# A change to a kernel

A Trainium2 kernel in raw Bass. Each change is traced through the code before it is run; then its result is given, and at the end why.

## The inputs

The reference program's inputs, by name, type and shape:

~~~text
L0_attn_x: float32 [32, 256, 128]
L0_attn_qkv_w: float32 [128, 384]
L0_attn_qkv_b: float32 [384]
L0_attn_rq_w: float32 [128, 32]
L0_attn_rq_b: float32 [32]
L0_attn_rkv_w: float32 [128, 64]
L0_attn_rkv_b: float32 [64]
L0_attn_rout_w: float32 [32, 128]
L0_attn_rout_b: float32 [128]
L0_attn_out_w: float32 [128, 128]
L0_attn_out_b: float32 [128]
L0_attn_gl_w: float32 [8, 1]
L0_attn_gr_w: float32 [8, 1]
L0_ffn_weight: float32 [128, 128]
L0_ffn_ln_gamma: float32 [128]
L0_ffn_ln_beta: float32 [128]
L1_attn_W_qkv: float32 [128, 384]
L1_attn_b_qkv: float32 [384]
L1_attn_W_out: float32 [128, 128]
L1_attn_b_out: float32 [128]
L1_attn_w_sur: float32 [128]
L1_attn_b_sur: float32 []
L1_attn_threshold: float32 []
L1_ffn_w1_w: float32 [512, 128]
L1_ffn_w1_s: float32 [512]
L1_ffn_w2_w: float32 [512, 128]
L1_ffn_w2_s: float32 [512]
L1_ffn_h1_w: float32 [512, 512]
L1_ffn_h1_s: float32 [512]
L1_ffn_h2_w: float32 [512, 512]
L1_ffn_h2_s: float32 [512]
L1_ffn_w3_w: float32 [128, 512]
L1_ffn_w3_s: float32 [128]
~~~

## The kernel

This version passes the check below. Parts that the changes do not touch are left out, as marked.

~~~python
from contextlib import ExitStack
import numpy as np
import concourse.bass as bass
from concourse import mybir
F32 = mybir.dt.float32
BF16 = mybir.dt.bfloat16
I32 = mybir.dt.int32
ALU = mybir.AluOpType
ACT = mybir.ActivationFunctionType
AX_X = mybir.AxisListType.X
P = 128
NB, T, D = 32, 256, 128
BLK = T // P
# ... lines 14 to 17 left out
HID = 512
HC = HID // P
BANK = 512
# ... lines 21 to 25 left out
LN_EPS, FFN_LN_EPS, FFN_EPS, QB = 1e-5, 1e-3, 1e-5, 128.0
MIN_COSH = float(np.float32(1.0 + 1e-7))
PRE = 8
PRE_CHUNKS = NB * T // (P * PRE)
SCOLS = H * T + H * P
UNIT = 2 * BANK
UNITS = SCOLS // UNIT
def shape_constants():
# ... lines 34 to 39 left out
    first = own | ((q == 0) & (k == 0))
# ... lines 41 to 71 left out
class Sequence:
    def __init__(self, t, lag):
        self.t, self.lag = t, lag
    def index(self):
        return self.t - self.lag
class Signal:
    def __init__(self, sem, per=1, step=1, start=0):
        self.sem, self.per, self.step, self.start = sem, per, step, start
    def at(self, s, n=None):
        n = self.per if n is None else n
        each = self.per * self.step
        return s.t * each + (n * self.step + self.start - s.lag * each)
class Phase:
    def __init__(self, t0, trips, stages):
        self.t0, self.trips, self.stages = t0, trips, stages
# ... lines 87 to 94 left out
class Run:
    def __init__(self, phase, t):
        self.phase, self.t = phase, t
        self.first, self.middle, self.last, self.end, self.out = (Sequence(t, LAG[n]) if n in phase.stages else None for n in LAG)
    def before(self):
        if self.phase.trips > 1:
            return Run(self.phase, self.t - 1)
        return next(Run(p, self.t - 1) for p in PHASES if p.t0 <= self.t - 1 < p.t0 + p.trips)
class Buffer:
    def __init__(self, ap, uses, full, free):
        self.ap, self.uses, self.full, self.free = ap, uses, full, free
    def use(self, run, name):
        before = 0
        for ph in PHASES:
            names = [n for stage, n in self.uses if stage in ph.stages]
            if ph is run.phase:
# ... lines 111 to 116 stand in the diff
    def wait_free(self, pe):
        pe.wait_ge(self.free, self.count + 1)
    def wait_full(self, eng):
# ... lines 120 to 126 stand in the diff
    ctx = ExitStack()
    with ctx:
        def sb(name, shape, dt=F32):
            return ctx.enter_context(nc.sbuf_tensor(name, list(shape), dt))
# ... lines 131 to 133 left out
        def sig(name, per=1, step=1, start=0):
            s = Signal(sem(name), per, step, start)
            if start:
                ahead.append(s)
            return s
# ... lines 139 to 154 left out
        w_sur, b_sur, thresh = sb("w_sur", [P, D]), sb("b_sur", [P, 1]), sb("thresh", [P, 1])
        w1t, w2t = sb("w1t", [P, HID]), sb("w2t", [P, HID])
        h1t, h2t = sb("h1t", [P, HC, HID]), sb("h2t", [P, HC, HID])
        s1, s2, g1, g2 = (sb(n, [P, HC]) for n in ("s1", "s2", "g1", "g2"))
        w3t = sb("w3t", [P, HC, D])
        mhalf = sb("mhalf", [P, 2 * PRE])
        minus1 = sb("minus1", [P, 1])
        ksign = sb("ksign", [P, BLK * 2 * H])
        zc, zs = sb("zc", [P, SCOLS]), sb("zs", [P, SCOLS])
# ... lines 164 to 172 left out
        thr, nthr = sb("thr", [P, 1]), sb("nthr", [P, 1])
# ... lines 174 to 177 left out
        st, mv = sb("st", [P, BLK, 6]), sb("mv", [P, BLK, 2])
        ve, rs = sb("ve", [P, BLK]), sb("rs", [P, BLK])
        ve2, rs2 = sb("ve2", [P, BLK]), sb("rs2", [P, BLK])
        xn, xf = sb("xn", [P, BLK, D]), sb("xf", [P, BLK, D])
        xn_t, xa_t, xq_t = sb("xn_t", [P, T]), sb("xa_t", [P, T]), sb("xq_t", [P, T])
        pooled = sb("pooled", [P, 2, NLAT])
        qk_t, resid = sb("qk_t", [P, 2 * T]), sb("resid", [P, 2 * T])
        parts = sb("parts", [P, 3, 2 * T], BF16)
# ... lines 186 to 203 left out
        mixed, out_t = gr, sb("out_t", [P, T])
        x1 = sb("x1", [P, BLK, D])
# ... lines 206 to 220 stand in the diff
        y1 = local
        hid1, hid2, hid3 = (sb(n, [P, HC, T]) for n in ("hid1", "hid2", "hid3"))
        xatt, xold = sb("xatt", [P, BLK, D]), sb("xold", [P, BLK, D])
        scr = nc.dram_tensor("scr", [2, 2, P, len(SLOTS), T], BF16, kind="Internal").ap()
        pu = ctx.enter_context(nc.psum_tensor("pu", [P, 2, UNIT], F32))
        pav = ctx.enter_context(nc.psum_tensor("pav", [P, 2 * BANK], F32))
        pm = ctx.enter_context(nc.psum_tensor("pm", [P, 2, BANK], F32))
# ... lines 228 to 241 stand in the diff
        score_banks = buffer("unit0", pu[:, 0, :], UNIT_USES[0]) | buffer("unit1", pu[:, 1, :], UNIT_USES[1]) | buffer("av", pav[:, :], AV_USES)
        misc_banks = buffer("misc0", pm[:, 0, :], MISC_USES[0]) | buffer("misc1", pm[:, 1, :], MISC_USES[1])
        unit = avuse = lambda run, n: score_banks[n].use(run, n)
        misc = lambda run, n: misc_banks[n].use(run, n)
# ... lines 246 to 250 left out
        cols_ready, all_ready = sem("cols_ready"), sem("all_ready")
        weights_ready = sem("weights_ready")
# ... lines 253 to 259 stand in the diff
        parts_ready = [sig("parts_ready0"), sig("parts_ready1")]
        scr_written = [sig("scr_written0", 6, 16), sig("scr_written1", 6, 16)]
        stacked = [sig("stacked0", 3, 16, start=1), sig("stacked1", 3, 16, start=1)]
        rq_ready, rk_ready, rv_ready = sig("rq_ready"), sig("rk_ready"), sig("rv_ready")
        nmax_ready = [sig("nmax_ready0"), sig("nmax_ready1")]
        masked0 = sig("masked0", UNITS + 1)
        gsum_ready, glog_ready, gexp_ready, gate_ready = (sig(n) for n in ("gsum_ready", "glog_ready", "gexp_ready", "gate_ready"))
# ... lines 267 to 278 stand in the diff
        sil_ready = sig("sil_ready", HC)
# ... lines 280 to 286 stand in the diff
            def __call__(self, ins, after=None):
                self.n += 1
# ... lines 289 to 292 left out
            def end(self):
# ... lines 294 to 297 left out
        def apart(eng):
            eng.sem_inc(passed, 1)
# ... lines 300 to 337 left out
        def _(sp):
# ... lines 339 to 346 left out
            def stack(layer, s, run):
# ... lines 348 to 357 left out
                sp.wait_ge(scr_written[layer].sem, scr_written[layer].at(s))
                apart(sp)
                if layer == 0 and run.middle is not None:
                    unit(run, f"exp{UNITS - 1}").wait_full(sp)
                    apart(sp)
                if layer == 1 and run.last is not None:
                    unit(run, f"cosh{UNITS - 1}").wait_full(sp)
                    apart(sp)
                half = P // 2
                for e in range(2):
                    sp.dma_start(q_st[layer][e * half:(e + 1) * half, :, e, :],
                                 scr[layer, 0].rearrange("(p e d) s t -> e (d s) p t", e=2, d=HD)[e]).then_inc(stacked[layer].sem, 16)
                sp.dma_start(k_st[layer][:], scr[layer, 1].rearrange("(p r) s t -> (r s) p t", p=HP)).then_inc(stacked[layer].sem, 16)
            def load_x(i):
                sp.dma_start(x[:], x_seq[bass.ds(i, 1)].rearrange("o p k d -> p (o k) d")).then_inc(x_in.sem, 16)
            def iteration(run):
# ... lines 374 to 389 stand in the diff
            load_x(0)
            phases(sp, iteration)
            sp.wait_ge(out_done.sem, out_done.at(Sequence(NB - 1, 0)))
        @block.vector
        def _(dve):
# ... lines 395 to 420 left out
                def link(ins, after=None):
                    nonlocal links
                    links += 1
                    ins.then_inc(pre_link, 1)
                    dve.wait_ge(pre_link, c * PRE_LINKS + links)
                    if after:
                        after(dve)
# ... lines 428 to 465 left out
            V.tensor_scalar(w_qs[:], wr, beta[:], None, ALU.mult).then_inc(weights_ready, 1)
            def moments(dst_st, dst_mv, dst_ve, src, eps, ready, link):
                for k in range(BLK):
                    last = V.bn_stats(dst_st[:, k, :], src[:, k, :])
                link(last, apart)
                for k in range(BLK):
                    last = V.bn_aggr(dst_mv[:, k, :], dst_st[:, k, :])
                link(last)
                V.tensor_scalar(dst_ve[:], dst_mv[:, :, 1], eps, None, ALU.add).then_inc(ready.sem, 1)
            def normed(dst, src, mvs, rstd, ready, s):
                dve.wait_ge(ready.sem, ready.at(s))
# ... lines 477 to 487 stand in the diff
                total, rec = rsum, rrec
                link(V.tensor_scalar(total[:].unsqueeze(2), t[:, :, HD:HD + 1], 0.5, None, ALU.max))
# ... lines 490 to 493 left out
                V.tensor_tensor(dst[:].rearrange("p k (h d) -> p (k h) d", d=HD), t[:, :, 0:HD],
                                bc(rec[:].unsqueeze(2), [P, BLK * H, HD]), ALU.mult).then_inc(use.free, 1)
            def heads_reduced(u, n, blocks, op, negate):
                heads, width = (8, P) if n < 2 else (4, T)
                h = 8 * n if n < 2 else 4 * (n - 2)
# ... lines 499 to 506 stand in the diff
                V.tensor_copy(pooled[:, 1, :], pooled[:, 0, :]).then_inc(pooled_ready.sem, 1)
            def latent_projections(run, f):
                u = misc(run, "rqkv")
                u.wait_full(dve)
                V.tensor_scalar(rq_t[:], u.ap[0:LD, 0:T], b_rq[:], None, ALU.add).then_inc(rq_ready.sem, 1)
# ... lines 512 to 515 left out
                V.tensor_tensor(rk_m[:], bc(rk_t[:].unsqueeze(1), [LD, LH, NLAT]), bc(lat_rows[:].unsqueeze(2), [LD, LH, NLAT]), ALU.mult).then_inc(rk_ready.sem, 1)
                V.tensor_tensor(rv_st[:, :, 0:LD], bc(rv[:].unsqueeze(1), [P, LH // 2, LD]), lat_cols[:], ALU.mult).then_inc(rv_ready.sem, 1)
            def values0(run, f):
                u = misc(run, "v")
                u.wait_full(dve)
                V.tensor_tensor(v_st[0][:, :, :, 0:HD], u.ap[:, 0:T].rearrange("p (k h d) -> p k h d", k=BLK, d=HD),
                                bc(b_v0[:].rearrange("p (h d) -> p h d", d=HD).unsqueeze(1), [P, BLK, H, HD]), ALU.add).then_inc(u.free, 1)
# ... lines 523 to 534 left out
            def latent_norm(run, link):
# ... lines 536 to 540 left out
                V.tensor_tensor(lat[:].rearrange("p k (h d) -> p k h d", h=LH), t[:, :, 0:LD].rearrange("p k (h d) -> p k h d", h=LH),
                                bc(lrec[:].unsqueeze(3), [P, BLK, LH, LD // LH]), ALU.mult).then_inc(u.free, 1)
            def remote_bias(run):
                u = misc(run, "rem")
                u.wait_full(dve)
                V.tensor_tensor(remote[:], u.ap[:, 0:T].rearrange("p (k d) -> p k d", k=BLK), bc(b_rout[:].unsqueeze(1), [P, BLK, D]), ALU.add).then_inc(u.free, 1)
            def gate_logits(m):
                dve.wait_ge(gsum_ready.sem, gsum_ready.at(m))
                V.tensor_reduce(out=glog[:], in_=gl[:].rearrange("p k (h d) -> p (k h) d", d=HD), axis=AX_X, op=ALU.add).then_inc(glog_ready.sem, 1)
            def gate_sigmoid(m):
                dve.wait_ge(gexp_ready.sem, gexp_ready.at(m))
                V.tensor_scalar(gate[:], gexp[:], 0.5, 0.5, ALU.mult, ALU.add).then_inc(gate_ready.sem, 1)
            def layer0_out(run, m):
                u = misc(run, "y0")
                u.wait_full(dve)
                if run.last:
                    dve.wait_ge(x1res_ready.sem, x1res_ready.at(run.last))
# ... lines 558 to 565 stand in the diff
                if run.last:
                    dve.wait_ge(v1_ready.sem, v1_ready.at(run.last))
                for k, name in enumerate(("qkv1a", "qkv1b")):
# ... lines 569 to 571 left out
                    V.tensor_tensor(u_qk[:, k, :], u.ap[:, 0:2 * D], b_qk1[:], ALU.add).then_inc(u.free, 1)
# ... lines 573 to 575 left out
                link(V.tensor_reduce(out=mink[:], in_=sq[:, :, 1:HD], axis=AX_X, op=ALU.add))
                link(V.tensor_tensor(mink[:], mink[:], sq[:, :, 0], ALU.subtract))
                V.tensor_scalar(mink[:], mink[:], 1e-8, None, ALU.max).then_inc(mink_ready.sem, 1)
            def sinh_series(m, link):
# ... lines 580 to 589 stand in the diff
                link(V.tensor_tensor(sfac[:], epos[:], eneg[:], ALU.subtract))
                link(V.scalar_tensor_tensor(sfac[:], sfac[:], 0.5, rnom[:], ALU.mult, ALU.mult), apart)
                link(V.copy_predicated(sfac[:], small[:].bitcast(I32), poly[:]))
                link(V.tensor_tensor(sfac[:], sfac[:], ksign[:], ALU.mult))
                e3 = emb[:].rearrange("p k (h d) -> p (k h) d", d=HD)
                link(V.tensor_tensor(e3, u_qk[:].rearrange("p k (h d) -> p (k h) d", d=HD), bc(sfac[:].unsqueeze(2), [P, NV, HD]), ALU.mult))
                V.tensor_scalar(e3[:, :, 0:1], ctime[:].unsqueeze(2), 0.5, None, ALU.mult).then_inc(emb_ready.sem, 1)
# ... lines 597 to 601 left out
            def silu_product(run, l, c):
                u = misc(run, f"f1_{c}")
                dve.wait_ge(sil_ready.sem, sil_ready.at(l, c + 1))
                V.scalar_tensor_tensor(hid1[:, c, :], u.ap[:, T:2 * T], s2[:, c:c + 1], hid1[:, c, :], ALU.mult, ALU.mult).then_inc(u.free, 1)
            def clamp_minima(run):
                unit(run, f"min{UNITS - 1}").wait_drained(dve)
                V.tensor_scalar(zmin[:], zmin[:], MIN_COSH, None, ALU.max).then_inc(zmin_ready.sem, 1)
            def clamp_cosh(run, n):
                u = unit(run, f"cosh{n}")
                u.wait_full(dve)
                V.tensor_scalar(zc[:, n * UNIT:(n + 1) * UNIT], u.ap, MIN_COSH, None, ALU.max).then_inc(u.free, 1)
            def sum_minima(l):
                dve.wait_ge(zsr_ready.sem, zsr_ready.at(l))
                V.tensor_tensor(zmin[:], zmin[:], zsr[:], ALU.add).then_inc(zsum_ready.sem, 1)
# ... lines 616 to 622 stand in the diff
                link(V.scalar_tensor_tensor(nmax[1][:], z3, -1.0, z3, ALU.mult, ALU.mult))
                link(V.tensor_copy(nmax2[1][:, :, 0:H], nmax[1][:]))
                V.tensor_tensor(nmax2[1][:, :, MLO:MLO + H], nmax[1][:], nmax2[1][:, :, 0:H], ALU.subtract).then_inc(nmax_ready[1].sem, 1)
            def shift(run, l, n):
                c = slice(n * UNIT, (n + 1) * UNIT)
                dve.wait_ge(sq_done[n % 2].sem, sq_done[n % 2].at(l, n // 2 + 1))
                u = unit(run, f"sub{n}")
                u.wait_full(dve)
                V.tensor_tensor(zc[:, c], zs[:, c], u.ap, ALU.add).then_inc(u.free, 1)
            def hidden(run, name, dst, g, a):
                u = misc(run, f"{name}_{a}")
                u.wait_full(dve)
                for c in range(2):
                    o = 2 * a + c
                    last = V.tensor_scalar(dst[:, o, :], u.ap[:, c * T:(c + 1) * T], g[:, o:o + 1], None, ALU.mult)
                last.then_inc(u.free, 1)
            def attention_out(run, e):
# ... lines 640 to 643 left out
                V.tensor_tensor(xatt[:], u.ap[:, 0:T].rearrange("p (k d) -> p k d", k=BLK), x1res[:], ALU.add).then_inc(u.free, 1)
            def output(run, o):
                u = misc(run, "yffn")
                dve.wait_ge(xold_ready.sem, xold_ready.at(o))
                u.wait_full(dve)
                V.tensor_tensor(xold[:], u.ap[:, 0:T].rearrange("p (k d) -> p k d", k=BLK), xold[:], ALU.add).then_inc(u.free, 1)
            def iteration(run):
# ... lines 651 to 654 left out
                for n in range(UNITS):
                    if m:
                        heads_reduced(unit(run, f"max{n}"), n, nblocks, ALU.max, True)
                    if f and n == 1:
                        dve.wait_ge(x_in.sem, x_in.at(f))
# ... lines 660 to 671 stand in the diff
                    if e and n == 1:
                        head_norm(1, avuse(run, "avT1"), y1, link[E], spike)
# ... lines 674 to 681 left out
                for n in range(UNITS):
                    if l:
                        clamp_cosh(run, n)
                    if m and n == 2:
# ... lines 686 to 757 stand in the diff
                for one in link.values():
                    one.end()
            phases(dve, iteration)
        @block.gpsimd
        def _(pool):
            G = nc.gpsimd
            RMAX, RADD = bass.bass_isa.ReduceOp.max, bass.bass_isa.ReduceOp.add
            pool.wait_ge(cols_ready, 1)
            G.partition_all_reduce(wall[:], wcol[:], P, RADD).then_inc(all_ready, 1)
            with pool.Fori(0, 2 * PRE_CHUNKS) as c:
                pool.wait_ge(pre_var, c + 1)
                G.tensor_tensor(prs[:], pve[:], mhalf[:, 0:PRE], ALU.pow).then_inc(pre_rstd, 1)
            pool.wait_ge(cols_ready, 2)
            G.partition_all_reduce(gall[:], gcol[:], P, RMAX).then_inc(all_ready, 1)
            d4 = lambda a: a[:].rearrange("p k (h d) -> p (k h) d", d=HD)
# ... lines 773 to 778 stand in the diff
                c = prob0[:, n * UNIT:(n + 1) * UNIT]
                if n < 4:
                    t = c.rearrange("p (h q) -> p h q", q=T)
                    G.affine_select(out=t[:, :, 0:P], in_=t[:, :, 0:P], compare_op=ALU.is_gt, fill=0.0, base=0,
# ... lines 783 to 789 left out
            def window_edge(m):
                pool.wait_ge(masked0.sem, masked0.at(m, UNITS))
# ... lines 792 to 810 left out
            def square_cosh(run, l, n):
                c = slice(n * UNIT, (n + 1) * UNIT)
                unit(run, f"cosh{n}").wait_drained(pool)
                G.tensor_tensor(zs[:, c], zc[:, c], zc[:, c], ALU.mult).then_inc(squared[1].sem, 1)
            def causal(l, n):
                pool.wait_ge(exp1_done.sem, exp1_done.at(l, n + 1))
                apart(pool)
                c = prob1[:, n * UNIT:(n + 1) * UNIT]
                t = c.rearrange("p (h q) -> p h q", q=T)[:, :, 0:P] if n < 4 else c.rearrange("p (h q) -> p h q", q=P)
                G.affine_select(out=t, in_=t, compare_op=ALU.is_ge, fill=0.0, base=0, pattern=[[0, 4 if n < 4 else 8], [1, P]],
                                channel_multiplier=-1).then_inc(masked1.sem, 1)
            def iteration(run):
                f, m, l, e, o = run.first, run.middle, run.last, run.end, run.out
                link = links_of(pool, pool_link, run)
                if o:
                    pool.wait_ge(out_done.sem, out_done.at(o, 0))
                    apart(pool)
# ... lines 828 to 834 stand in the diff
                    apart(pool)
                    G.tensor_copy(v_st[1][:, :, :, 0:HD], v_new[:].rearrange("p k (h d) -> p k h d", d=HD)).then_inc(v1_ready.sem, 1)
# ... lines 837 to 842 stand in the diff
                    if l and n in SQUARED_BY_POOL:
# ... lines 844 to 856 stand in the diff
                    square(l, 1)
# ... lines 858 to 865 stand in the diff
        @block.scalar
        def _(act):
# ... lines 868 to 870 left out
            def transposes0(run, f):
# ... lines 872 to 874 left out
                act.wait_ge(xq_ready.sem, xq_ready.at(f, 0))
                S.activation(xa_t[:], u.ap[:, T:2 * T], ACT.Identity, bias=bet_col[:], scale=gam_col[:]).then_inc(u.free, 1)
            def hi_part(layer, other, s):
                if other:
                    act.wait_ge(scr_written[1 - layer].sem, scr_written[1 - layer].at(other))
                S.activation(parts[:, 0, :], qk_t[:], ACT.Copy).then_inc(hi_ready[layer].sem, 1)
# ... lines 881 to 923 left out
            def silu(run, l, c):
                u = misc(run, f"f1_{c}")
                u.wait_full(act)
                S.activation(hid1[:, c, :], u.ap[:, 0:T], ACT.Silu, scale=s1[:, c:c + 1]).then_inc(sil_ready.sem, 1)
            def gelu(layer, done):
                flat = layer[:].rearrange("p c t -> p (c t)")
                S.activation(flat, flat, ACT.Gelu).then_inc(done.sem, 1)
            def square_cosh(run, n):
                c = slice(n * UNIT, (n + 1) * UNIT)
                unit(run, f"cosh{n}").wait_drained(act)
                S.activation(zs[:, c], zc[:, c], ACT.Square).then_inc(squared[0].sem, 1)
            def minima_root(l, link):
                act.wait_ge(zmin_ready.sem, zmin_ready.at(l))
                link(S.activation(zsq[:], zmin[:], ACT.Square))
# ... lines 938 to 953 stand in the diff
                act.wait_ge(ln_done.sem, ln_done.at(l, n + 1))
                S.activation(zs[:, c], zs[:, c], ACT.Square).then_inc(sq_done[0].sem, 1)
            def weights1(run, n):
                c = slice(n * UNIT, (n + 1) * UNIT)
                unit(run, f"sub{n}").wait_drained(act)
                S.activation(prob1[:, c], zc[:, c], ACT.Exp, scale=-SCALE).then_inc(exp1_done.sem, 1)
# ... lines 960 to 965 stand in the diff
                    u = misc(run, "mT")
# ... lines 967 to 1002 left out
                    silu(run, l, 3)
# ... lines 1004 to 1017 stand in the diff
                    log(l, 0)
                    square_log(l, 0)
                    u = misc(run, "mT1")
# ... lines 1021 to 1049 left out
        def _(pe):
# ... lines 1051 to 1098 left out
            def attended_t(use_t, layer):
                use_t.wait_free(pe)
                for k in range(BLK):
                    for v in range(4):
                        last = PE.transpose(use_t.ap[:, k * BANK + v * P:k * BANK + (v + 1) * P], o_t[:, v, k * P:(k + 1) * P], ident[:])
                last.then_inc(use_t.full, 1)
# ... lines 1105 to 1180 left out
            def layer0_out(run, m):
# ... lines 1182 to 1200 left out
            def feed1(run, c):
                u = misc(run, f"f1_{c}")
                u.wait_free(pe)
                PE.matmul(u.ap[:, 0:T], w1t[:, c * P:(c + 1) * P], xn1_t[:], start=True, stop=True)
                PE.matmul(u.ap[:, T:2 * T], w2t[:, c * P:(c + 1) * P], xn1_t[:], start=True, stop=True).then_inc(u.full, 1)
            def feed(run, name, a, w, src):
                u = misc(run, f"{name}_{a}")
                u.wait_free(pe)
                for c in range(2):
                    o = 2 * a + c
                    for k in range(HC):
                        last = PE.matmul(u.ap[:, c * T:(c + 1) * T], w[:, k, o * P:(o + 1) * P], src[:, k, :], start=(k == 0), stop=(k == HC - 1))
                last.then_inc(u.full, 1)
            def feed_out(run):
                u = misc(run, "yffn")
                u.wait_free(pe)
                for k in range(BLK):
                    c = slice(k * P, (k + 1) * P)
                    for n in range(HC):
                        last = PE.matmul(u.ap[:, c], hid3[:, n, c], w3t[:, n, :], start=(n == 0), stop=(n == HC - 1))
                last.then_inc(u.full, 1)
# ... lines 1222 to 1224 left out
            def output(run):
                misc(run, "yT").wait_drained(pe)
                u = misc(run, "y1")
                u.wait_free(pe)
                for k in range(BLK):
                    c = slice(k * P, (k + 1) * P)
                    last = PE.matmul(u.ap[:, c], out_t[:, c], w_out1[:], start=True, stop=True)
                last.then_inc(u.full, 1)
            def iteration(run):
# ... lines 1234 to 1236 left out
                shifts = lambda *units: [scores_by_key(unit(run, f"sub{n}"), 1, n, False, True) for n in units if l]
# ... lines 1238 to 1272 left out
                for n in range(UNITS):
# ... lines 1274 to 1280 left out
                        latent_tokens(run)
                    if m and n == 5:
# ... lines 1283 to 1327 stand in the diff
       "L0_attn_rout_b", "L0_attn_out_w", "L0_attn_out_b", "L0_attn_gl_w", "L0_attn_gr_w", "L0_ffn_weight", "L0_ffn_ln_gamma",
       "L0_ffn_ln_beta", "L1_attn_W_qkv", "L1_attn_b_qkv", "L1_attn_W_out", "L1_attn_b_out", "L1_attn_w_sur", "L1_attn_b_sur",
# ... lines 1330 to 1349 left out
~~~

## The check

Each version is built for the chip and then run in the instruction-level simulator with its race detector on. The run must end, and the outputs must be finite and agree with the reference within bounds. A version can fail by a data race, a semaphore race, a deadlock, NaN or inf, wrong values, a read of memory that it has not written, or a refusal by the build. The simulator fills memory that was never written with NaN and refuses most reads of bytes that still belong to an earlier tile.

## Change 1, to the kernel above

~~~diff
--- before.py
+++ after.py
@@ -111,6 +111,8 @@
                 break
             before += ph.trips * len(names)
         return Use(self, run.t * len(names) + (before + names.index(name) - run.phase.t0 * len(names)))
+def nth(n, units):
+    return sum((k in units) == (n in units) for k in range(n + 1))
 class Use:
     def __init__(self, buffer, count):
         self.ap, self.full, self.free, self.count = buffer.ap, buffer.full, buffer.free, count
@@ -120,7 +122,7 @@
         eng.wait_ge(self.full, self.count + 1)
     def wait_drained(self, eng):
         eng.wait_ge(self.free, self.count + 2)
-DVE_LINKS = {"first": 7, "middle": 29, "last": 4, "end": 3}
+DVE_LINKS = {"first": 3, "middle": 25, "last": 4, "end": 3}
 def bc(ap, shape):
     return ap.to_broadcast(list(shape))
 def build(nc, A, out):
@@ -206,15 +208,15 @@
         st1, mv1 = sb("st1", [P, BLK, 6]), sb("mv1", [P, BLK, 2])
         ve1, rs1 = sb("ve1", [P, BLK]), sb("rs1", [P, BLK])
         xn1 = sb("xn1", [P, BLK, D])
-        xs1 = resid[:, 0:BLK * D].rearrange("p (k d) -> p k d", k=BLK)
+        emb = sb("emb", [P, BLK, 2 * D])
+        xs1 = emb[:, 0, :].rearrange("p (k d) -> p k d", k=BLK)
         imp, eimp = sb("imp", [P, BLK]), sb("eimp", [P, BLK])
         xn1_t = sb("xn1_t", [P, T])
-        u_qk, u_sq = sb("u_qk", [P, BLK, 2 * D]), resid[:].rearrange("p (k d) -> p k d", k=BLK)
+        u_qk, u_sq = sb("u_qk", [P, BLK, 2 * D]), emb[:]
         v_new = sb("v_new", [P, BLK, D])
         NV = BLK * 2 * H
         mink, lnw, nom, rnom, epos, eneg = (sb(n, [P, NV]) for n in ("mink", "lnw", "nom", "rnom", "epos", "eneg"))
         ctime, sfac, wsmall, poly, small = (sb(n, [P, NV]) for n in ("ctime", "sfac", "wsmall", "poly", "small"))
-        emb = sb("emb", [P, BLK, 2 * D])
         x1res, spike = sb("x1res", [P, BLK, D]), sb("spike", [P, BLK])
         zmin, zsq, zsr, zd = (sb(n, [P, BLK * H]) for n in ("zmin", "zsq", "zsr", "zd"))
         prob1 = zs
@@ -228,14 +230,14 @@
         F, M, L, E, O = "first", "middle", "last", "end", "out"
         MAX, MIN, EXP, COSH, SUB = ([f"{n}{u}" for u in range(UNITS)] for n in ("max", "min", "exp", "cosh", "sub"))
         uses = lambda stage, names: [(stage, n) for n in names]
-        UNIT_USES = [uses(M, MAX[0::2]) + uses(L, MIN[0::2]) + uses(M, EXP[0::2]) + uses(L, SUB[0::3]),
-                     uses(M, MAX[1::2]) + uses(L, MIN[1::2]) + uses(L, COSH) + uses(L, SUB[1::3])]
+        PAIRS = [use for u in range(UNITS) for use in ((M, EXP[u]), (L, COSH[u]))]
+        UNIT_USES = [uses(M, MAX[0::2]) + uses(L, MIN[0::2]) + PAIRS[0::3] + uses(L, SUB[0::3]),
+                     uses(M, MAX[1::2]) + uses(L, MIN[1::2]) + PAIRS[1::3] + uses(L, SUB[1::3])]
         MISC_ORDER = [(M, "lmax"), (M, "mT"), (F, "xT"), (E, "yT"), (F, "qk"), (E, "y1"), (M, "lexp"), (M, "lo"), (M, "loT"), (M, "latT"),
-                      (M, "rem"), (E, "f2_0"), (E, "f2_1"), (L, "f1_0"), (L, "f1_1"), (L, "f1_2"), (L, "f1_3"), (M, "mixT"), (M, "y0"),
-                      (F, "rqkv"), (F, "v"), (L, "mT1"), (M, "x1T"), (M, "qkv1a"), (M, "qkv1b"), (O, "yffn"), (E, "f3_0"), (M, "embT"),
-                      (E, "f3_1")]
+                      (M, "rem"), (O, "yffn"), (F, "rqkv"), (F, "v"), (L, "f1_0"), (L, "f1_1"), (E, "f3_0"), (L, "f1_2"), (L, "f1_3"), (M, "mixT"),
+                      (M, "y0"), (E, "f3_1"), (L, "mT1"), (M, "x1T"), (M, "qkv1a"), (M, "qkv1b"), (L, "f2_0"), (M, "embT"), (L, "f2_1")]
         MISC_USES = [MISC_ORDER[0::2], MISC_ORDER[1::2]]
-        AV_USES = uses(E, ["av1", "avT1"]) + uses(M, EXP[1::2]) + uses(M, ["av0", "avT0"]) + uses(L, SUB[2::3])
+        AV_USES = uses(E, ["av1", "avT1"]) + PAIRS[2::3] + uses(M, ["av0", "avT0"]) + uses(L, SUB[2::3])
         def buffer(name, ap, users):
             one = Buffer(ap, users, sem(name + "_full"), sig(name + "_free", start=1).sem)
             return {n: one for _, n in users}
@@ -253,7 +255,7 @@
         pre_link = sem("pre_link")
         x_in = sig("x_in", 1, 16)
         var0, rstd0, var0b, rstd0b = sig("var0"), sig("rstd0"), sig("var0b"), sig("rstd0b")
-        xn_ready, xres_ready, xf_ready = sig("xn_ready", start=1), sig("xres_ready", start=1), sig("xf_ready")
+        xn_ready, xres_ready, xf_ready = sig("xn_ready"), sig("xres_ready"), sig("xf_ready")
         xq_ready = sig("xq_ready", start=1)
         pooled_ready = sig("pooled_ready")
         hi_ready = [sig("hi_ready0"), sig("hi_ready1")]
@@ -267,12 +269,14 @@
         mixed_ready = sig("mixed_ready")
         var1, rstd1, xn1_ready, x1res_ready = sig("var1"), sig("rstd1"), sig("xn1_ready"), sig("x1res_ready")
         imp_ready, eimp_ready = sig("imp_ready"), sig("eimp_ready")
+        xs1_ready = sig("xs1_ready")
         mink_ready, exps_ready, emb_ready = (sig(n) for n in ("mink_ready", "exps_ready", "emb_ready"))
         v1_ready, spike_ready = sig("v1_ready"), sig("spike_ready")
         zmin_ready, zsr_ready, zsum_ready, zln_ready = (sig(n) for n in ("zmin_ready", "zsr_ready", "zsum_ready", "zln_ready"))
-        sqrt_done, sum_done, ln_done, exp1_done, masked1 = (
-            sig(n, UNITS) for n in ("sqrt_done", "sum_done", "ln_done", "exp1_done", "masked1"))
-        SQUARED_BY_POOL = (1, 4)
+        sqrt_done, ln_done, exp1_done, masked1 = (
+            sig(n, UNITS) for n in ("sqrt_done", "ln_done", "exp1_done", "masked1"))
+        SQUARED_BY_POOL, SUMMED_BY_POOL = (1, 4), (1, 3)
+        sum_done = [sig("sum_done_dve", UNITS - len(SUMMED_BY_POOL)), sig("sum_done_pool", len(SUMMED_BY_POOL))]
         squared = [sig("squared_act", UNITS - len(SQUARED_BY_POOL)), sig("squared_pool", len(SQUARED_BY_POOL))]
         hid2_ready, hid3_ready, xold_ready = sig("hid2_ready"), sig("hid3_ready"), sig("xold_ready")
         sq_done = [sig(f"sq_done{k}", UNITS // 2) for k in range(2)]
@@ -280,7 +284,7 @@
         out_done = sig("out_done", 1, 16, start=1)
         dve_link = {F: sig("dve_first", DVE_LINKS[F]), M: sig("dve_middle", DVE_LINKS[M]), L: sig("dve_last", DVE_LINKS[L]), E: sig("dve_end", DVE_LINKS[E])}
         act_link = {M: sig("act_middle", 2), L: sig("act_last", 1)}
-        pool_link = {M: sig("pool_middle", 3)}
+        pool_link = {F: sig("pool_first", 5), M: sig("pool_middle", 3)}
         class Links:
             def __init__(self, eng, counter, seq):
                 self.eng, self.counter, self.seq, self.n = eng, counter, seq, 0
@@ -374,16 +378,16 @@
                 f, m, o = run.first, run.middle, run.out
                 if f:
                     stack(0, f, run)
-                    if run.phase.trips > 1 or run.t + 1 < NB:
-                        sp.wait_ge(xn_ready.sem, xn_ready.at(f))
-                        apart(sp)
-                        sp.wait_ge(xres_ready.sem, xres_ready.at(f))
-                        apart(sp)
-                        load_x(f.index() + 1)
                 if o:
                     misc(run, "yffn").wait_drained(sp)
                     apart(sp)
                     sp.dma_start(out_seq[bass.ds(o.index(), 1)].rearrange("o p k d -> p (o k) d"), xold[:]).then_inc(out_done.sem, 16)
+                if f and (run.phase.trips > 1 or run.t + 1 < NB):
+                    sp.wait_ge(xn_ready.sem, xn_ready.at(f))
+                    apart(sp)
+                    sp.wait_ge(xres_ready.sem, xres_ready.at(f))
+                    apart(sp)
+                    load_x(f.index() + 1)
                 if m:
                     stack(1, m, run)
             sp.wait_ge(zeros_set, 2)
@@ -477,11 +481,11 @@
                 for k in range(BLK):
                     last = V.tensor_scalar(dst[:, k, :], src[:, k, :], mvs[:, k, 0:1], rstd[:, k:k + 1], ALU.subtract, ALU.mult)
                 return last
-            def split(layer, s, link):
-                dve.wait_ge(hi_ready[layer].sem, hi_ready[layer].at(s))
+            def split1(m, link):
+                dve.wait_ge(hi_ready[1].sem, hi_ready[1].at(m))
                 link(V.tensor_tensor(resid[:], qk_t[:], parts[:, 0, :], ALU.subtract))
                 link(V.tensor_copy(parts[:, 1, :], resid[:]))
-                V.tensor_tensor(parts[:, 2, :], resid[:], parts[:, 1, :], ALU.subtract).then_inc(parts_ready[layer].sem, 1)
+                V.tensor_tensor(parts[:, 2, :], resid[:], parts[:, 1, :], ALU.subtract).then_inc(parts_ready[1].sem, 1)
             def head_norm(layer, use, dst, link, extra=None):
                 use.wait_full(dve)
                 t = use.ap.rearrange("p (n c) -> p n c", c=32)
@@ -499,8 +503,12 @@
                 dst = blocks[0 if n < 2 else 1][:, h:h + heads]
                 u.wait_full(dve)
                 V.tensor_reduce(out=dst, in_=u.ap.rearrange("p (h k) -> p h k", k=width), axis=AX_X, op=op, negate=negate).then_inc(u.free, 1)
-            def clip_input(f):
-                V.tensor_scalar(xq_t[:], xa_t[:], thr[:], nthr[:], ALU.min, ALU.max).then_inc(xq_ready.sem, 1)
+            def normed_again(f):
+                dve.wait_ge(xn_ready.sem, xn_ready.at(f))
+                dve.wait_ge(rstd0b.sem, rstd0b.at(f))
+                for k in range(BLK):
+                    last = V.tensor_scalar(xf[:, k, :], xn[:, k, :], rs2[:, k:k + 1], None, ALU.mult)
+                last.then_inc(xf_ready.sem, 1)
             def pool_tokens(run, f, link):
                 misc(run, "xT").wait_drained(dve)
                 link(V.tensor_reduce(out=pooled[:, 0, :], in_=xn_t[:].rearrange("p (l c) -> p l c", c=POOL), axis=AX_X, op=ALU.add))
@@ -558,8 +566,7 @@
                 V.tensor_tensor(x1[:], u.ap[:, 0:T].rearrange("p (k d) -> p k d", k=BLK), xres[:], ALU.add).then_inc(u.free, 1)
                 u.wait_drained(dve)
             def importance(m, link):
-                dve.wait_ge(parts_ready[1].sem, parts_ready[1].at(m))
-                link(V.tensor_tensor(xs1, xn1[:], bc(w_sur[:].unsqueeze(1), [P, BLK, D]), ALU.mult))
+                dve.wait_ge(xs1_ready.sem, xs1_ready.at(m))
                 link(V.tensor_reduce(out=imp[:], in_=xs1, axis=AX_X, op=ALU.add))
                 V.tensor_scalar(imp[:], imp[:], b_sur[:], None, ALU.add).then_inc(imp_ready.sem, 1)
             def projections1(run, m, link):
@@ -580,10 +587,11 @@
                 dve.wait_ge(mink_ready.sem, mink_ready.at(m))
                 V.tensor_scalar(small[:].bitcast(I32), mink[:], 1.0, None, ALU.is_le)
                 link(V.tensor_scalar(wsmall[:], mink[:], 1.0, None, ALU.min))
-                link(V.tensor_scalar(poly[:], wsmall[:], 1.0 / 110, 1.0, ALU.mult, ALU.add))
-                for d in (72, 42, 20, 6):
-                    link(V.scalar_tensor_tensor(poly[:], poly[:], 1.0 / d, wsmall[:], ALU.mult, ALU.mult))
-                    link(V.tensor_scalar(poly[:], poly[:], 1.0, None, ALU.add))
+                coefficients = [1.0 / np.prod(np.arange(2, 2 * k + 2, dtype=np.float64)) for k in (5, 4, 3, 2, 1)]
+                link(V.tensor_scalar(poly[:], wsmall[:], float(coefficients[0]), None, ALU.mult))
+                for c in coefficients[1:]:
+                    link(V.scalar_tensor_tensor(poly[:], poly[:], float(c), wsmall[:], ALU.add, ALU.mult))
+                link(V.tensor_scalar(poly[:], poly[:], 1.0, None, ALU.add))
             def embedding(m, link):
                 dve.wait_ge(exps_ready.sem, exps_ready.at(m))
                 V.tensor_tensor(ctime[:], epos[:], eneg[:], ALU.add)
@@ -616,7 +624,7 @@
             def sum_cosh(l, n):
                 c = slice(n * UNIT, (n + 1) * UNIT)
                 dve.wait_ge(sqrt_done.sem, sqrt_done.at(l, n + 1))
-                V.tensor_tensor(zc[:, c], zc[:, c], zs[:, c], ALU.add).then_inc(sum_done.sem, 1)
+                V.tensor_tensor(zc[:, c], zc[:, c], zs[:, c], ALU.add).then_inc(sum_done[0].sem, 1)
             def least_squares(l, link):
                 dve.wait_ge(zln_ready.sem, zln_ready.at(l))
                 z3 = zd[:].rearrange("p (k h) -> p k h", k=BLK)
@@ -660,12 +668,10 @@
                         moments(st, mv, ve, x, LN_EPS, var0, link[F])
                     if f and n == 3:
                         normed(xn, x, mv, rs, rstd0, f).then_inc(xn_ready.sem, 1)
-                        dve.wait_ge(xn_ready.sem, xn_ready.at(f))
-                        moments(st, mv, ve2, xn, FFN_LN_EPS, var0b, link[F])
                 if m:
                     latent_maxima(run, m, link[M])
                 if f:
-                    normed(xf, xn, mv, rs2, rstd0b, f).then_inc(xf_ready.sem, 1)
+                    normed_again(f)
                 for n in range(UNITS):
                     if l:
                         heads_reduced(unit(run, f"min{n}"), n, zblocks, ALU.min, False)
@@ -686,72 +692,66 @@
                         latent_out(run)
                     if m and n == 4:
                         latent_norm(run, link[M])
+                if m:
+                    remote_bias(run)
+                if l:
+                    sum_minima(l)
+                if o:
+                    output(run, o)
+                if l:
+                    sum_cosh(l, 0)
+                    sum_cosh(l, 2)
                 if f:
-                    split(0, f, link[F])
-                if m:
-                    remote_bias(run)
-                if l:
-                    sum_minima(l)
-                    for n in range(3):
-                        sum_cosh(l, n)
-                if e:
-                    hidden(run, "f2", hid2, g1, 0)
-                if l:
-                    sum_cosh(l, 3)
+                    latent_projections(run, f)
                 if m:
                     head_norm(0, avuse(run, "avT0"), local, link[M])
-                if e:
-                    hidden(run, "f2", hid2, g1, 1)
+                if f:
+                    values0(run, f)
                 if l:
                     sum_cosh(l, 4)
                 if m:
                     gate_logits(m)
                 if l:
                     sum_cosh(l, 5)
+                if m:
+                    gate_sigmoid(m)
+                if l:
                     silu_product(run, l, 0)
                     silu_product(run, l, 1)
-                if m:
-                    gate_sigmoid(m)
+                if e:
+                    hidden(run, "f3", hid3, g2, 0)
                 if l:
                     silu_product(run, l, 2)
                     silu_product(run, l, 3)
                 if m:
                     layer0_out(run, m)
                     moments(st1, mv1, ve1, x1, LN_EPS, var1, link[M])
-                if f:
-                    misc(run, "xT").wait_drained(dve)
-                    clip_input(f)
-                    latent_projections(run, f)
-                    values0(run, f)
-                if l:
-                    least_squares(l, link[L])
-                if m:
-                    normed(xn1, x1, mv1, rs1, rstd1, m).then_inc(xn1_ready.sem, 1)
-                if l:
-                    shift(run, l, 0)
-                if m:
-                    projections1(run, m, link[M])
-                if l:
-                    shift(run, l, 1)
-                if m:
-                    sinh_series(m, link[M])
-                if l:
-                    shift(run, l, 2)
-                if m:
-                    embedding(m, link[M])
-                if o:
-                    output(run, o)
-                if l:
-                    shift(run, l, 3)
-                if e:
-                    hidden(run, "f3", hid3, g2, 0)
-                if m:
-                    split(1, m, link[M])
-                if l:
-                    shift(run, l, 4)
                 if e:
                     hidden(run, "f3", hid3, g2, 1)
                 if l:
+                    least_squares(l, link[L])
+                if m:
+                    normed(xn1, x1, mv1, rs1, rstd1, m).then_inc(xn1_ready.sem, 1)
+                if l:
+                    shift(run, l, 0)
+                if m:
+                    projections1(run, m, link[M])
+                if l:
+                    shift(run, l, 1)
+                if m:
+                    sinh_series(m, link[M])
+                if l:
+                    shift(run, l, 2)
+                if m:
+                    embedding(m, link[M])
+                if l:
+                    shift(run, l, 3)
+                    hidden(run, "f2", hid2, g1, 0)
+                if m:
+                    split1(m, link[M])
+                if l:
+                    shift(run, l, 4)
+                    hidden(run, "f2", hid2, g1, 1)
                     shift(run, l, 5)
                 if m:
                     importance(m, link[M])
@@ -773,6 +773,31 @@
             def power(dst, src, var, done, s):
                 pool.wait_ge(var.sem, var.at(s))
                 G.tensor_tensor(dst[:], src[:], mhalf[:, 0:BLK], ALU.pow).then_inc(done.sem, 1)
+            def power_again(f, link):
+                pool.wait_ge(rstd0.sem, rstd0.at(f))
+                link(G.tensor_tensor(ve2[:], mv[:, :, 1], rs[:], ALU.mult))
+                link(G.tensor_tensor(ve2[:], ve2[:], rs[:], ALU.mult), apart)
+                link(G.tensor_scalar(ve2[:], ve2[:], FFN_LN_EPS, None, ALU.add))
+                G.tensor_tensor(rs2[:], ve2[:], mhalf[:, 0:BLK], ALU.pow).then_inc(rstd0b.sem, 1)
+            def split0(f, link):
+                pool.wait_ge(hi_ready[0].sem, hi_ready[0].at(f))
+                link(G.tensor_tensor(resid[:], qk_t[:], parts[:, 0, :], ALU.subtract))
+                apart(pool)
+                link(G.tensor_copy(parts[:, 1, :], resid[:]))
+                G.tensor_tensor(parts[:, 2, :], resid[:], parts[:, 1, :], ALU.subtract).then_inc(parts_ready[0].sem, 1)
+            def clip_input(run, f):
+                if run.middle:
+                    misc(run, "y0").wait_drained(pool)
+                misc(run, "xT").wait_drained(pool)
+                apart(pool)
+                G.tensor_scalar(xq_t[:], xa_t[:], thr[:], nthr[:], ALU.min, ALU.max).then_inc(xq_ready.sem, 1)
+            def sum_cosh(l, n):
+                c = slice(n * UNIT, (n + 1) * UNIT)
+                pool.wait_ge(sqrt_done.sem, sqrt_done.at(l, n + 1))
+                G.tensor_tensor(zc[:, c], zc[:, c], zs[:, c], ALU.add).then_inc(sum_done[1].sem, 1)
+            def importance_products(run, m):
+                misc(run, "embT").wait_full(pool)
+                G.tensor_tensor(xs1, xn1[:], bc(w_sur[:].unsqueeze(1), [P, BLK, D]), ALU.mult).then_inc(xs1_ready.sem, 1)
             def window(run, n):
                 unit(run, f"exp{n}").wait_drained(pool)
                 apart(pool)
@@ -828,7 +853,7 @@
                     G.tensor_copy(xold[:], xatt[:]).then_inc(xold_ready.sem, 1)
                 if f:
                     power(rs, ve, var0, rstd0, f)
-                    power(rs2, ve2, var0b, rstd0b, f)
+                    power_again(f, link[F])
                 if l:
                     if e:
                         avuse(run, "av1").wait_full(pool)
@@ -837,6 +862,8 @@
                     if e:
                         misc(run, "y1").wait_drained(pool)
                     G.tensor_tensor(x1res[:], x1[:], bc(b_out1[:].unsqueeze(1), [P, BLK, D]), ALU.add).then_inc(x1res_ready.sem, 1)
+                if f:
+                    split0(f, link[F])
                 for n in range(UNITS):
                     if m:
                         window(run, n)
@@ -844,13 +871,17 @@
                         square_cosh(run, l, n)
                 if m:
                     window_edge(m)
+                if l:
+                    for n in SUMMED_BY_POOL:
+                        sum_cosh(l, n)
+                if m:
                     gate_products(run, link[M])
                     mix(m, link[M])
+                if f:
+                    clip_input(run, f)
                 if m:
                     power(rs1, ve1, var1, rstd1, m)
                 if f:
-                    if m:
-                        misc(run, "y0").wait_drained(pool)
                     pool.wait_ge(x_in.sem, x_in.at(f))
                     G.tensor_tensor(xres[:], x[:], bc(b_out0[:].unsqueeze(1), [P, BLK, D]), ALU.add).then_inc(xres_ready.sem, 1)
                 if l:
@@ -858,8 +889,14 @@
                     square(l, 3)
                     causal(l, 0)
                     square(l, 5)
-                    for n in range(1, UNITS):
-                        causal(l, n)
+                    causal(l, 1)
+                    causal(l, 2)
+                if m:
+                    importance_products(run, m)
+                if l:
+                    causal(l, 3)
+                    causal(l, 4)
+                    causal(l, 5)
                 for one in link.values():
                     one.end()
             phases(pool, iteration)
@@ -938,16 +975,16 @@
                 S.activation(zsr[:], zsq[:], ACT.Sqrt, bias=minus1[:]).then_inc(zsr_ready.sem, 1)
             def root(l, n):
                 c = slice(n * UNIT, (n + 1) * UNIT)
-                by_pool = n in SQUARED_BY_POOL
-                earlier = sum((k in SQUARED_BY_POOL) == by_pool for k in range(n + 1))
-                act.wait_ge(squared[by_pool].sem, squared[by_pool].at(l, earlier))
+                done = squared[n in SQUARED_BY_POOL]
+                act.wait_ge(done.sem, done.at(l, nth(n, SQUARED_BY_POOL)))
                 S.activation(zs[:, c], zs[:, c], ACT.Sqrt, bias=minus1[:]).then_inc(sqrt_done.sem, 1)
             def minima_log(l):
                 act.wait_ge(zsum_ready.sem, zsum_ready.at(l))
                 S.activation(zd[:], zmin[:], ACT.Ln).then_inc(zln_ready.sem, 1)
             def log(l, n):
                 c = slice(n * UNIT, (n + 1) * UNIT)
-                act.wait_ge(sum_done.sem, sum_done.at(l, n + 1))
+                done = sum_done[n in SUMMED_BY_POOL]
+                act.wait_ge(done.sem, done.at(l, nth(n, SUMMED_BY_POOL)))
                 S.activation(zs[:, c], zc[:, c], ACT.Ln).then_inc(ln_done.sem, 1)
             def square_log(l, n):
                 c = slice(n * UNIT, (n + 1) * UNIT)
@@ -960,6 +997,14 @@
             def iteration(run):
                 f, m, l, e, o = run.first, run.middle, run.last, run.end, run.out
                 link = links_of(act, act_link, run)
+                if o:
+                    misc(run.before(), "f3_0").wait_drained(act)
+                    misc(run.before(), "f3_1").wait_drained(act)
+                    gelu(hid3, hid3_ready)
+                if e:
+                    misc(run.before(), "f2_0").wait_drained(act)
+                    misc(run.before(), "f2_1").wait_drained(act)
+                    gelu(hid2, hid2_ready)
                 if e:
                     copied(avuse(run, "av1"), o_t[:].rearrange("p v t -> p (v t)"), pav[:, :])
                 if m:
@@ -1004,14 +1049,6 @@
                 if m:
                     u = misc(run, "mixT")
                     copied(u, out_t[:], u.ap[:, 0:T])
-                if o:
-                    misc(run.before(), "f3_0").wait_drained(act)
-                    misc(run.before(), "f3_1").wait_drained(act)
-                    gelu(hid3, hid3_ready)
-                if e:
-                    misc(run, "f2_0").wait_drained(act)
-                    misc(run, "f2_1").wait_drained(act)
-                    gelu(hid2, hid2_ready)
                 S.preload_act_table_set(LOG_EXP)
                 if l:
                     minima_log(l)
@@ -1283,45 +1320,47 @@
                         latent_back(run)
                 if m:
                     latent_project(run)
-                if e:
-                    misc(run.before(), "f1_2").wait_drained(pe)
-                    misc(run.before(), "f1_3").wait_drained(pe)
-                    feed(run, "f2", 0, h1t, hid1)
+                if o:
+                    pe.wait_ge(hid3_ready.sem, hid3_ready.at(o))
+                    feed_out(run)
                 if m:
                     pe.wait_ge(masked0.sem, masked0.at(m))
                     attend(avuse(run, "av0"), 0, prob0)
-                if e:
-                    feed(run, "f2", 1, h1t, hid1)
-                if m:
-                    attended_t(avuse(run, "avT0"), 0)
-                if l:
-                    for c in range(HC):
-                        feed1(run, c)
-                if m:
-                    layer0_out(run, m)
                 if f:
                     project_latent(run, f)
                     project_values0(run)
+                if m:
+                    attended_t(avuse(run, "avT0"), 0)
+                if l:
+                    feed1(run, 0)
+                    feed1(run, 1)
+                if e:
+                    pe.wait_ge(hid2_ready.sem, hid2_ready.at(e))
+                    feed(run, "f3", 0, h2t, hid2)
+                if l:
+                    feed1(run, 2)
+                    feed1(run, 3)
+                if m:
+                    layer0_out(run, m)
+                if e:
+                    feed(run, "f3", 1, h2t, hid2)
                 if l:
                     maxima_t(misc(run, "mT1"), 1, l)
                     misc(run, "mT1").wait_drained(pe)
                 shifts(0)
                 if m:
                     project1(run, m)
-                shifts(1, 2)
-                if o:
-                    pe.wait_ge(hid3_ready.sem, hid3_ready.at(o))
-                    feed_out(run)
-                shifts(3)
-                if e:
-                    pe.wait_ge(hid2_ready.sem, hid2_ready.at(e))
-                    feed(run, "f3", 0, h2t, hid2)
+                shifts(1, 2, 3)
+                if l:
+                    misc(run, "f1_2").wait_drained(pe)
+                    misc(run, "f1_3").wait_drained(pe)
+                    feed(run, "f2", 0, h1t, hid1)
                 if m:
                     pe.wait_ge(emb_ready.sem, emb_ready.at(m))
                     transposed(misc(run, "embT"), [emb[:, 0, 0:D], emb[:, 1, 0:D], emb[:, 0, D:2 * D], emb[:, 1, D:2 * D]])
                 shifts(4)
-                if e:
-                    feed(run, "f3", 1, h2t, hid2)
+                if l:
+                    feed(run, "f2", 1, h1t, hid1)
                 shifts(5)
             phases(pe, iteration)
 _IN = ["L0_attn_x", "L0_attn_qkv_w", "L0_attn_qkv_b", "L0_attn_rq_w", "L0_attn_rq_b", "L0_attn_rkv_w", "L0_attn_rkv_b", "L0_attn_rout_w",
~~~

### Trace

1. The hunks in order.
- `nth` is added. `DVE_LINKS` becomes first 3, middle 25.
- `xs1` and `u_sq` move from `resid` to `emb`.
- EXP and COSH rotate over unit0, unit1 and av through `PAIRS`. `MISC_ORDER` is reordered, `f2` goes from stage E to L, and `yffn` moves earlier.
- `xn_ready` and `xres_ready` lose `start=1`. `xs1_ready` is new, `sum_done` becomes two signals, and `pool_link` gains F with 5.
- SP stores the output before `load_x`.
- DVE loses the second `moments`, `split(0)`, `clip_input`, two `sum_cosh` and the `xs1` product. The sinh series is rewritten and its order changed.
- Pool gains `power_again`, `split0`, `clip_input`, `sum_cosh` and `importance_products`.
- ACT moves the gelus to the iteration start. PE is reordered.

2. Link counts. DVE first loses two from `moments` and two from `split`: 7 − 4 = 3. In middle, the old series has wsmall, poly and eight more, 10. The new one has wsmall, one, four, one, 7. `importance` loses one: 29 − 3 − 1 = 25. Pool first: three in `power_again`, two in `split0`, 5. All agree.

3. Arithmetic. `coefficients` are 1/11!, 1/9!, 1/7!, 1/5!, 1/3!. The loop gives (…+1/9!)w, down to (…+1/3!)w, then +1. The old nested 1/6, 1/20, 1/42, 1/72, 1/110 expands to the same series. `power_again` forms var·rs²+eps; `xn` has zero mean, so `xn*rs2` equals the old second normalization up to rounding.

4. Misc banks. Even entries: lmax, xT, qk, lexp, loT, rem, rqkv, f1_0, f3_0, f1_3, y0, mT1, qkv1a, f2_0, f2_1. Odd: mT, yT, y1, lo, latT, yffn, v, f1_1, f1_2, mixT, f3_1, x1T, qkv1b, embT. The printed PE tail issues yffn, rqkv, v, f1_0, f1_1, f3_0, f1_2, f1_3, the layer-0 pair, f3_1, mT1, project1, f2_0, embT, f2_1. Each bank sees its list in order.

5. Does DVE free those banks without a cycle? rqkv needs rem (`remote_bias`), v needs yffn (`output`); both come earlier on DVE. f1_0 needs rqkv, f1_1 needs v. f3_0 needs `silu_product(0)`, f1_2 needs product 1, f1_3 needs `hidden f3_0`, which DVE runs before products 2 and 3. f2_0 needs qkv1a; `hidden f2_0` precedes `split1`, as PE's f2_0 precedes embT. No cycle here. `gate_sigmoid` now stands before products 0 and 1; a gate activation placed after silu 2 on ACT would close a cycle, but those ACT lines are left out.

6. `run.before()` on the first steady trip uses the steady name count. The result is exact if equally many names follow in both phases. After f2_0 comes only f2_1. After f3_0 come only L and M names, and after f3_1 only M names. A preceding F, M, L, E trip has them all, so the count holds.

7. Score slots: u0 gets EXP0, COSH1, EXP3, COSH4; u1 gets COSH0, EXP2, COSH3, EXP5; av gets EXP1, COSH2, EXP4, COSH5. Same-n pairs never share a buffer, so their order does not matter. EXP n needs clamp n−2, COSH n needs exp n−1. COSH5 drains before av0, by `wait_free`. The exp/cosh loop on PE is left out, but one n-ordered loop fits.

8. `emb` aliasing. Pool writes `xs1` only after `misc(run, "embT").wait_full(pool)`, so PE has read `emb`. DVE reads after `xs1_ready` and rewrites `emb` as `u_sq` later in its own queue. `sq` is reduced into `mink` with links before `e3` overwrites it. Closed by the two waits and the links, the one on DVE's reduce of `xs1` included.

9. `resid`, `parts` and `qk_t` now have Pool and DVE users. `split0` waits `hi_ready[0]`; `hi_part` waits `scr_written[1 - layer]`, which follows the earlier `split1`. In reverse, `hi_ready[1]` follows `scr_written[0]`. Can ACT overwrite `qk_t` from embT while Pool still reads it? embT follows `emb_ready`, which follows DVE's wait on `rstd1`. Pool issues that after `split0`, whose first read it has link-waited. Ordered.

10. Does `clip_input` deadlock, since it waits y0 while `project_latent` now precedes y0 on PE? If project_latent read this trip's `xq_t`, it would. The y0 wait is taken only with `run.middle`, guarding the previous sequence's `xq_t`. This suggests layer0_out is the reader, one sequence later; the readers are left out. The rewrite of `xa_t` is guarded by `xq_ready.at(f, 0)`. The `xres` write keeps its y0 wait, now earlier on Pool.

11. Early rqkv and v overwrite `rq_t`, `rv_st` and `v_st[0]`. DVE waits on fulls PE issues after the latents and `attend(av0)`. The Trainium skill's TensorE page says matmuls complete in program order, so those reads are over.

12. Split sums: `nth` gives 1, 1, 2, 2, 3, 4 for n = 0..5. DVE runs 0, 2, 4, 5 (per 4), Pool 1, 3 (per 2). Each waits `sqrt_done` n+1, after every reader of that `zc` slice. Pool squares 1 and 4 before it sums, so the roots can finish.

13. hid buffers. `hid2` is rewritten after PE's f3, as f2 is issued later; gelu waits f2 drained and f3 waits `hid2_ready`. `hid3` is likewise rewritten after `feed_out`. `hid1` is rewritten only after the next f1, later than f2 on PE.

14. Pool statistics: `mv` is read after var0, and DVE rewrites it only after waiting `rstd0b`. Pool operands are all SBUF, as the GPSIMD page requires. Each Pool read-after-write goes through a link or signal. `thr` and `w_sur` reach Pool through DVE signals later than setup.

15. `split0` sits before Pool's windows. It waits on ACT's `hi_part`; this blocks only if hi_part follows the roots, on unseen lines. `importance_products` waits embT after `causal(2)`; PE's sub 0..3 precede embT, so it proceeds. `xn_ready` without start keeps `at(f)` consistent.

16. No fault is shown. The riskiest new access is Pool's `xs1` write into `emb`, closed by the embT `wait_full`. What remains is a deadlock through the hidden ACT order. The forecast is a pass.

Verdict before the run: it passes the check (chance of passing: 77 in 100).

### Result

The version passed the check.

## Why change 1 passed

A near version failed with a data race:

~~~text
RaceCondition: Single-core race (core 0)
READ(xn) without proper synchronization with prior op WRITE(xn) which is DVE instruction #456, but this READ is only synchronized with DVE instructions through #455.
Prior Instruction I-715 : DVE TensorScalarPtr wait:S[rstd0]>=1 out=[dt.float32@xn_set:[[256, 128], [1, 128]]] in=[dt.float32@x_set:[[256, 128], [1, 128]], dt.float32@mv_set:[[4, 128], [1, 1]], dt.float32@rs_set:[[2, 128], [1, 1]]] op0=AluOpType.subtract reverse0=False op1=AluOpType.mult reverse1=False apply_transpose=False is_tensor_scalar_addr=False is_scalar_tensor_tensor=False is_tensor_tensor_scan=False negate_second_output=False 
[cut]
~~~

From that version to this one:

~~~diff
--- before.py
+++ after.py
@@ -505,4 +505,5 @@
                 V.tensor_reduce(out=dst, in_=u.ap.rearrange("p (h k) -> p h k", k=width), axis=AX_X, op=op, negate=negate).then_inc(u.free, 1)
             def normed_again(f):
+                dve.wait_ge(xn_ready.sem, xn_ready.at(f))
                 dve.wait_ge(rstd0b.sem, rstd0b.at(f))
                 for k in range(BLK):
~~~

`normed_again` reads `xn` on DVE, and `normed(xn, ...)` wrote it earlier on the same queue. In the kernel before the change, DVE ran `dve.wait_ge(xn_ready.sem, xn_ready.at(f))` before the second `moments`, whose chain gave `var0b` and then `rstd0b`. Change 1 deletes that block with its wait. The new `power_again` makes `rs2` on Pool from `mv` and `rs` alone, so `rstd0b` follows `rstd0` and says nothing about `xn`.

The line that keeps this right is the same wait, now first in `normed_again`. The near version lacks only that line. Its message names `WRITE(xn)` as DVE instruction #456, a subtract-and-multiply waiting `S[rstd0]>=1`, and says the read is synchronized only through #455. The reader is not printed; likely it is the first multiply of `normed_again` in the first trip. #455 is then likely the `ve` write that `var0` passes on to Pool and back through `rstd0b`.

The rule comes from the message: DVE program order does not order this read after the write. The Trainium skill's VectorE page agrees that the pipeline drain does not make a same-engine read-after-write safe. Whether the near version would read stale `xn` on a chip is not run.

The trace in hindsight. The forecast was right, but the trace never closed the deciding place: step 3 checks only the arithmetic of `xn*rs2`, step 14 orders `mv`, and step 15 mentions `xn_ready` only for its start value. None asks what orders DVE's read of `xn` once `rstd0b` no longer depends on it. Step 16 ranks `xs1` as riskiest instead.

The result settles, for this check, the open doubts about a cycle through the gate activation (step 5), the exp/cosh loop (step 7), a deadlock over `xq_t` (step 10, whose reader stays unprinted) and the place of `hi_part` (step 15). These rested on left-out lines, as did step 14's claim that `thr` and `w_sur` reach Pool through DVE signals.

To carry over. When a change recomputes a statistic from other inputs and deletes the block that consumed a buffer, check whether the new ready signal still implies that buffer's write; if not, the later VectorE read needs a wait that covers that write or an explicit drain, even on the same engine.
